# A change to a kernel

A Trainium2 kernel in Tile. Each change is traced through the code before it is run; then its result is given, and at the end why.

## The kernel

This version passes the check below. Parts that the changes do not touch are left out, as marked.

~~~python
import math
from contextlib import ExitStack
import concourse.bass as bass
import concourse.tile as tile
from concourse import mybir
from concourse.masks import make_identity
from concourse._compat import with_exitstack
F32 = mybir.dt.float32
F32R = mybir.dt.float32r
BF16 = mybir.dt.bfloat16
I32 = mybir.dt.int32
U32 = mybir.dt.uint32
AF = mybir.ActivationFunctionType
ALU = mybir.AluOpType
AX = mybir.AxisListType
ET = mybir.EngineType
PSUM = bass.MemoryType.PSUM
DRAM = bass.MemoryType.DRAM
P = 128
D = 256
KC = D // P
H = 8
C = D // H
NE = 8
EPS = 1e-5
# ... lines 26 to 40 left out
    (ps, pn), (fs, fn) = [list(d) for d in ap.ap]
    return bass.AP(tensor=ap.tensor, offset=ap.offset + fs * (fn - 1), ap=[[ps, pn], [-fs, fn]])
class InOrder:
    def __init__(self, tc, of):
        self.tc, self.of = tc, of
    def __getattr__(self, name):
# ... lines 47 to 49 left out
        if self.of is self.tc.nc or not callable(v):
            return v
        def issue(*args, **kw):
            w = v(*args, **kw)
            self.tc.keep_in_program_order(w)
            return w
        return issue
def in_turn(gens):
    gens = list(gens)
    while gens:
        gens = [g for g in gens if next(g, g) is not g]
@with_exitstack
def gps_kernel(ctx: ExitStack, tc: tile.TileContext, a: dict, out: bass.AP, dbg=None):
    nc = tc.nc
    x = a["x"]
    N = x.shape[0]
    E = a["src"].shape[0]
    NT = -(-N // P)
    NP = NT * P
    LAST = N - (NT - 1) * P
    EP = max(d for d in range(1, P + 1) if E % d == 0)
    EC = E // EP
    EPAD = -(-E // (8 * UB)) * 8 * UB
    EROW = EPAD // P
    NU = -(-E // UB) + NT - 1
    NG = -(-NU // GU)
    NU = NG * GU
    NU1 = -(-E // P) + NT - 1
    NGR = min(30, E // P // GB)
    NGB = NGR * GB
    PB = NGR // 2 * GB
    assert NGB == 2 * PB and PB <= P
    EW = -(-E // P) - NGB
    EM = P * EW
    NV = min(32, NT)
    ANS = NV << 20
    assert NT <= SB and EW + NGB <= EROW and EW >= KD
    def rows(t):
        return LAST if t == NT - 1 else P
    tb_groups = [range(t, min(t + 7, NT)) for t in range(0, NT, 7)]
    quads = [range(t, min(t + 4, NT)) for t in range(0, NT, 4)]
    const = ctx.enter_context(tc.tile_pool(name="const", bufs=1))
    dram = ctx.enter_context(tc.tile_pool(name="dram", bufs=1, space=DRAM))
    ident = const.tile([P, P], F32, name="ident")
    make_identity(nc, ident)
    iota2 = const.tile([P, 2 * P], F32, name="iota2")
    iota = iota2[:, :P]
    iota2b = const.tile([P, 2 * P], BF16, name="iota2b")
    iota_b = iota2b[:, :P]
    pcol = const.tile([P, 1], F32, name="pcol")
    tok = const.tile([P, NT], F32, name="tok")
    with tc.tile_pool(name="ints", bufs=1) as ints:
        iota_i = ints.tile([P, 2 * P], I32, name="iota_i")
        nc.gpsimd.iota(iota_i, pattern=[[1, 2 * P]], base=0, channel_multiplier=0)
        nc.vector.tensor_copy(iota2, iota_i)
        nc.vector.tensor_copy(iota2b, iota2)
        pcol_i = ints.tile([P, 1], I32, name="pcol_i")
# ... lines 107 to 125 left out
    for h in range(P // C):
        s = slice(h * C, (h + 1) * C)
        nc.vector.memset(blockmask[s, s], 1.0 / N)
    zacc = const.tile([P, XW], F32, name="zacc")
    nc.vector.memset(zacc, 0.0)
    dinv = const.tile([P, NT], F32, name="dinv")
# ... lines 132 to 138 left out
    xl_tab = dram.tile([NP, XW], F32, name="xl_tab")
    xr_tab = dram.tile([NP, 2 * D], F32, name="xr_tab")
# ... lines 141 to 143 left out
    row0_d = dram.tile([NP + P + 1, 1], F32, name="row0_d")
    def edges_of(d, s0, n):
        return view(edges_d, (d << 20) + s0 * P, [[SB * P, P], [P, n], [1, P]])
    def clear_edges():
        z = 448
        for d in range(NV):
            w = nc.sync.dma_start(
                view(edges_d, d << 20, [[SB * P, P], [z, NT * P // z], [1, z]]),
                zacc.bitcast(BF16)[:, :z].unsqueeze(1).to_broadcast([P, NT * P // z, z]),
            )
            tc.keep_in_program_order(w)
            yield
    clear = clear_edges()
    def some(gen, n):
        for _ in range(n):
            next(gen, None)
    def pin(w):
        tc.keep_in_program_order(w)
    def log_exp_tables():
        tc.keep_in_program_order(nc.scalar.preload_act_table_set("natural_log_exp_and_others"))
    def rsqrt(pool, v, tag):
        r, c = [pool.tile(list(v.shape), F32, tag=f"{tag}{i}", name=f"{tag}{i}") for i in "rc"]
        nc.scalar.activation(r, v, AF.Ln)
        nc.scalar.activation(r, r, AF.Exp, scale=-0.5)
        nc.vector.tensor_mul(c, r, r)
        nc.vector.tensor_mul(c, c, v)
        nc.vector.tensor_scalar(c, c, -0.5, 1.5, op0=ALU.mult, op1=ALU.add)
        nc.vector.tensor_mul(v, r, c)
    def layer_norm(pool, xs, outs, factors=None):
        for _ in layer_norm_pieces(pool, xs, outs, factors):
            pass
    def layer_norm_pieces(pool, xs, outs, factors=None):
        n = len(xs)
        mv = pool.tile([P, 7, 2], F32, tag="ln_mv", name="ln_mv")
        if factors:
            rstd, off = factors
        else:
            rstd = pool.tile([P, n], F32, tag=f"ln_rstd{n}", name="ln_rstd")
            off = pool.tile([P, n], F32, tag=f"ln_off{n}", name="ln_off")
        for i, xt in enumerate(xs):
            st = pool.tile([P, 6], F32, tag="ln_st", name="ln_st")
            nc.vector.bn_stats(out=st, in_=xt)
            nc.vector.bn_aggr(out=mv[:, i, :], in_=st)
            yield
        nc.vector.tensor_scalar(rstd, mv[:, :n, 1], EPS, None, op0=ALU.add)
        rsqrt(pool, rstd, f"ln_{n}")
        nc.vector.scalar_tensor_tensor(off, mv[:, :n, 0], -1.0, rstd, op0=ALU.mult, op1=ALU.mult)
        for i, (xt, ot) in enumerate(zip(xs, outs)):
            yield
            nc.scalar.activation(
                ot, xt, AF.Identity, bias=off[:, i : i + 1], scale=rstd[:, i : i + 1]
            )
    def transpose_in(psum, src, dst, bufs=2):
        pt = psum.tile([P, KC, P], F32, tag="tp", name="pt", bufs=bufs)
        for c in range(KC):
            nc.tensor.transpose(pt[:, c, :], src[:, c * P : (c + 1) * P], ident)
        nc.scalar.copy(dst, pt)
    def transposes(pool, psum, s, n, bufs):
        next(s["ln"], None)
        yield
        s["vT"] = vT = pool.tile([P, KC, 7, P], F32, tag="vT", name="vT")
        for i in range(n):
            next(s["ln"], None)
            transpose_in(psum, s["xr"][:, i, :], vT[:, :, i, :], bufs)
            yield
    def logits_of(pool, psum, psum1, s, n, w):
        lT = pool.tile([NE, 7, P], F32, tag="lT", name="lT")
        gs = psum1.tile([P, 7, NE], F32, tag="gs", name="gs")
        for i, m in ((0, min(4, n)), (4, n - 4)):
            if m > 0:
                ps = psum.tile([P, 4, P], F32, tag="o", name="ps_lT", bufs=3)
                mm(ps[:NE, :m, :], [(w[:, k, :], s["vT"][:, k, i : i + m, :]) for k in range(KC)])
                nc.scalar.copy(lT[:, i : i + m, :], ps[:NE, :m, :])
        yield
# ... lines 218 to 220 left out
    def run_stages(*stages):
        nonlocal nc
        nc = InOrder(tc, nc)
        ng = len(tb_groups)
        for k in range(ng + max(lag for _, lag in stages)):
            in_turn(stage(tb_groups[k - lag]) for stage, lag in stages if 0 <= k - lag < ng)
        nc = tc.nc
# ... lines 228 to 241 left out
    def load_tiles(dst, ap, grp, eng):
        n, t0 = len(grp), grp[0]
        whole = n if rows(grp[-1]) == P else n - 1
        if whole:
            eng.dma_start(dst[:, :whole, :], tiles(ap, t0, whole))
        if whole < n:
            nc.vector.memset(dst[:, whole, :], 0.0)
            eng.dma_start(dst[:LAST, whole, :], ap[(t0 + whole) * P : (t0 + whole) * P + LAST, :])
    def store_tiles(ap, src, grp, eng):
        n, t0 = len(grp), grp[0]
        whole = n if rows(grp[-1]) == P else n - 1
# ... lines 253 to 256 left out
    def mm(ps, pairs, pin=False):
        for i, (l, r) in enumerate(pairs):
            w = nc.tensor.matmul(ps, lhsT=l, rhs=r, start=i == 0, stop=i == len(pairs) - 1)
            if pin and i == 0:
                tc.keep_in_program_order(w)
# ... lines 262 to 285 left out
        nc.vector.tensor_reduce(cnt, gt, axis=AX.X, op=ALU.add)
        ps = psum.tile([1, 1], F32, name="oo_ps")
        nc.tensor.matmul(ps, lhsT=cnt, rhs=ones[:, 0:1], start=True, stop=True)
# ... lines 289 to 298 left out
        ps = psum.tile([P, 2, P], F32, tag="cs_ps", name="cs_ps")
# ... lines 300 to 307 left out
        slot = pool.tile([EP, EC], F32, tag="cs_slot", name="cs_slot")
# ... lines 309 to 357 left out
        ps = psum.tile([P, P], F32, tag="bs", name="bs_ps")
        nc.tensor.matmul(ps, lhsT=ones, rhs=dg, start=True, stop=True)
# ... lines 360 to 363 left out
        nc.vector.tensor_scalar(lt, ps, thr, None, op0=ALU.is_lt, op1=ALU.add, accum_out=k)
# ... lines 365 to 378 left out
        ps = psum.tile([P, P], F32, tag="bs", name="bs_ps2")
# ... lines 380 to 389 left out
        t0 = T("t0", [P, NT])
# ... lines 391 to 417 left out
        nc.vector.tensor_reduce(b, m, axis=AX.X, op=ALU.add)
        nc.vector.tensor_mul(m, m, dv.unsqueeze(1).to_broadcast([P, ng, NT]))
        t = T("t", [P, ng])
        nc.vector.tensor_reduce(t, m, axis=AX.X, op=ALU.add)
# ... lines 422 to 485 left out
        ps = psum.tile([P, P], F32, tag="cols", name="gb_ps")
# ... lines 487 to 499 left out
    def edge_rows(pool, psum, key, e_at):
# ... lines 501 to 520 left out
        ps = psum.tile([P, P], F32, tag="bs", name="er_ps")
# ... lines 522 to 525 left out
        ps = psum.tile([P, P], F32, tag="bs", name="er_ps2")
        nc.tensor.transpose(ps[:, 0:1], row[:, :P], ident[0:1, 0:1])
        first = pool.tile([P, 1], F32, name="er_first")
        nc.vector.tensor_copy(first, ps[:, 0:1])
        nc.vector.tensor_scalar(st, st, first, None, op0=ALU.max)
# ... lines 531 to 537 left out
        ps = psum.tile([P, P], F32, tag="bs", name="er_ps3")
# ... lines 539 to 543 left out
        nc.vector.tensor_scalar(vi, pos, first, None, op0=ALU.add)
# ... lines 545 to 587 left out
        ps = psum.tile([P, P], F32, tag="cols", name="mr_ps")
# ... lines 589 to 596 left out
        ps = psum.tile([P, P], F32, tag="cols", name="mr_ps2")
# ... lines 598 to 604 left out
        at = pool.tile([P, 2], F32, name="mr_at")
# ... lines 606 to 615 left out
        ps = psum.tile([P, P], F32, tag="cols", name="mr_ps3")
# ... lines 617 to 655 left out
    def gat_units(pool, psum, start):
# ... lines 657 to 664 left out
        last = pool.tile([1, NU], F32, name="gu_last")
# ... lines 666 to 669 left out
        nc.vector.tensor_scalar(unit_o, o, float(NT), None, op0=ALU.add)
# ... lines 671 to 716 left out
        ps = psum.tile([P, P], F32, tag="bs", name="ps_thr")
# ... lines 718 to 737 left out
    def gcn_units(pool, psum, start, e_src, e_dl, unit_b):
# ... lines 739 to 744 left out
        _, dl = local_dst(pool, b, got["dst"], P, "cu_dl", F32)
        to_columns(psum, dl, P, e_dl, nc.scalar.copy)
    with tc.tile_pool(name="ep", bufs=1) as ep, tc.tile_pool(name="eps", bufs=1, space=PSUM) as eps:
# ... lines 748 to 753 left out
        with tc.If(unsorted > 0):
            with tc.tile_pool(name="cs", bufs=1) as cs, tc.tile_pool(
# ... lines 756 to 758 left out
    with tc.tile_pool(name="p0", bufs=1) as p0, tc.tile_pool(name="p0w", bufs=2) as p0w, tc.tile_pool(
        name="ps0g", bufs=1, space=PSUM
    ) as ps0g:
        log_exp_tables()
        g_ps = [ps0g.tile([P, D + 1], F32, name=f"g_ps{c}") for c in range(KC)]
        with tc.tile_pool(name="ps0", bufs=2, space=PSUM) as ps0:
# ... lines 765 to 790 left out
            def project(grp):
# ... lines 792 to 819 left out
                ts = slice(t0 * P, (t0 + n) * P)
# ... lines 821 to 828 left out
            with tc.tile_pool(name="eq", bufs=1) as eq, tc.tile_pool(
# ... lines 830 to 845 left out
        ga.append(p0.tile([1, D + 1], F32, name="ga_row"))
        for c in range(KC):
            nc.vector.tensor_copy(ga[c][:, c * P :], g_ps[c][:, c * P :])
        with tc.tile_pool(name="ps0b", bufs=2, space=PSUM) as psb:
# ... lines 850 to 883 left out
            for c in range(KC):
                cs = slice(c * P, (c + 1) * P)
# ... lines 886 to 923 left out
    scatter = scatter_edges()
# ... lines 925 to 953 left out
    with tc.tile_pool(name="gatg", bufs=3) as gg, tc.tile_pool(name="gatw", bufs=2) as gw, tc.tile_pool(
# ... lines 955 to 1138 left out
        for _ in clear:
# ... lines 1140 to 1143 left out
    BK = 256
    REG0 = NP + BK
    NBK = (2 * N + NE * (BK - 1)) // BK
    XI = D + 2
    buf0 = dram.tile([NE * REG0 + BK, XI], F32, name="buf0")
    y_d = dram.tile([2 * NP, D], F32, name="y_d")
# ... lines 1150 to 1171 left out
    xp = nodes.enter_context(tc.tile_pool(name="xp", bufs=1))
    X = xp.tile([P, NT, D], F32, name="X")
# ... lines 1174 to 1177 left out
    xt = [X[:, t, :] for t in range(NT)]
# ... lines 1179 to 1183 left out
    m0p = m0_scope.enter_context(tc.tile_pool(name="m0", bufs=1))
# ... lines 1185 to 1189 left out
    with tc.tile_pool(name="m0g", bufs=2) as mg, tc.tile_pool(
        name="m0s", bufs=2, space=PSUM
    ) as ms, tc.tile_pool(name="m0t", bufs=1, space=PSUM) as ms1:
# ... lines 1193 to 1210 left out
        def add_layers(grp):
# ... lines 1212 to 1217 left out
            xg, ac, nT = X[:, gs_, :], accs[:, gs_, :], st0[t0]["nT"]
# ... lines 1219 to 1241 left out
        def normal0(grp):
# ... lines 1243 to 1245 left out
            ln = layer_norm_pieces(mg, [xt[t] for t in grp], [xr[:, i, :D] for i in range(n)])
# ... lines 1247 to 1252 left out
        def choose0(grp):
# ... lines 1254 to 1256 left out
            gs = yield from logits_of(mg, ms, ms1, s, n, wg)
            sc = mg.tile([P, 7, NE], F32, tag="sc", name="sc")
            nc.vector.tensor_add(sc[:, :n, :], gs[:, :n, :], bg.unsqueeze(1).to_broadcast([P, n, NE]))
# ... lines 1260 to 1269 left out
            for k in range(2):
                nc.vector.tensor_tensor(
                    hot[:, k, :n, :], io8.unsqueeze(1).to_broadcast([P, n, NE]),
                    idf[:, :n, k : k + 1].to_broadcast([P, n, NE]), op=ALU.is_equal,
                )
                if rows(grp[-1]) < P:
# ... lines 1276 to 1279 left out
            for _ in range(6):
                yield
            s.update(ct=places(ms1, mf, n), hot=hot)
        def place0(grp):
            n, t0 = len(grp), grp[0]
            s = st0.pop(t0)
            xr, ct, hot = s["xr"], s["ct"], s["hot"]
            place = mg.tile([P, 7, NE], F32, tag="place", name="place")
            nc.vector.tensor_add(place[:, :n, :], ct[:, :n, :], off0.unsqueeze(1).to_broadcast([P, n, NE]))
            nc.vector.tensor_add(off0, off0, ct[:, 7, :])
            slot = mg.tile([P, 2, 7], F32, tag="slot", name="slot")
            slot_i = mg.tile([P, 2, 7], I32, tag="slot_i", name="slot_i")
            nc.vector.tensor_mul(
                hot[:, :, :n, :], hot[:, :, :n, :], place[:, :n, :].unsqueeze(1).to_broadcast([P, 2, n, NE])
            )
            nc.vector.tensor_reduce(slot[:, :, :n], hot[:, :, :n, :], axis=AX.X, op=ALU.add)
            if rows(grp[-1]) < P:
                nc.vector.tensor_scalar(slot[:, :, n - 1], slot[:, :, n - 1], oob, None, op0=ALU.add)
            nc.vector.tensor_copy(slot_i[:, :, :n], slot[:, :, :n])
            some(scatter, 3)
            for i in range(n):
                for k in range(2):
                    w = nc.gpsimd.indirect_dma_start(
                        out=buf0, out_offset=bass.IndirectOffsetOnAxis(ap=slot_i[:, k, i : i + 1], axis=0),
# ... lines 1304 to 1308 left out
            yield
        run_stages((place0, 4), (add_layers, 0), (normal0, 1), (gate0, 2), (choose0, 3))
        nc.vector.tensor_scalar(off0, off0, 1.0, None, op0=ALU.add)
        nc.vector.tensor_copy(tail_r, off0[0:1, :])
        nc.vector.scalar_tensor_tensor(cnt, io8, -float(REG0), off0, op0=ALU.mult, op1=ALU.add)
# ... lines 1314 to 1319 left out
        nc.vector.tensor_tensor_scan(b1e, ones[:, :NE], nb, 0.0, op0=ALU.mult, op1=ALU.add)
        kio = mg.tile([P, NBK], F32, name="kio", bufs=1)
        nc.vector.tensor_copy(kio, iota2[:, :NBK])
        ge = mg.tile([P, NBK, NE], F32, name="ge", bufs=1)
        nc.vector.tensor_tensor(
            ge, b1e.unsqueeze(1).to_broadcast([P, NBK, NE]),
            kio.unsqueeze(2).to_broadcast([P, NBK, NE]), op=ALU.is_le,
        )
        nc.vector.tensor_reduce(ecol, ge, axis=AX.X, op=ALU.add)
        nc.vector.tensor_mul(ge, ge, nb.unsqueeze(1).to_broadcast([P, NBK, NE]))
        before = mg.tile([P, NBK], F32, name="before", bufs=1)
        nc.vector.tensor_reduce(before, ge, axis=AX.X, op=ALU.add)
        nc.vector.tensor_sub(before, kio, before)
        nc.vector.tensor_scalar_mul(before, before, float(BK))
        past = mg.tile([P, NBK], F32, name="past0", bufs=1)
        nc.vector.tensor_scalar(past, kio, b1e[:, NE - 1 :], None, op0=ALU.is_lt)
        nc.vector.tensor_mul(before, before, past)
        nc.vector.scalar_tensor_tensor(before, ecol, float(REG0), before, op0=ALU.mult, op1=ALU.add)
# ... lines 1338 to 1340 left out
        for e in range(NE):
# ... lines 1342 to 1348 left out
            tc.declare_no_dep(w.ins, group="rows0", reason="behind the rows of tokens")
            tc.add_to_no_dep_group("rows0", w.ins)
    sums_scope.close()
    with tc.tile_pool(name="m0b", bufs=2) as mb, tc.tile_pool(name="m0p", bufs=2, space=PSUM) as mp:
        def expert_in(k):
# ... lines 1354 to 1379 left out
            pt = mp.tile([P, KC, BK], F32, tag="xt", name="xbT")
# ... lines 1381 to 1388 left out
        def expert_hidden(s):
            h = mb.tile([P, FC0, BK], F32, tag="h0", name="h0")
            s["hs"] = hs_ = [mb.tile([P, FC0, BK], F32R, tag=f"hs{i}", name=f"hs{i}") for i in "hl"]
# ... lines 1392 to 1398 left out
            q = slice(0, FC0)
            split(hs_[0][:, q, :], hs_[1][:, q, :], h[:, q, :])
        def expert_out(s, k):
# ... lines 1402 to 1404 left out
            nc.vector.tensor_scalar(
                id_, xb[:, :, D + 1], ecol[:, k : k + 1], float(NP), op0=ALU.not_equal, op1=ALU.mult
            )
            nc.vector.tensor_add(id_i, id_, xb[:, :, D])
            for j in range(2):
                ps = mp.tile([P, D], F32, tag="y", name="ps_y")
                mm3(
                    ps,
                    [([v[:, f, j * P : (j + 1) * P] for v in s["hs"]], [w[:, f, :] for w in s["w2s"]]) for f in range(FC0)],
                )
                y = mb.tile([P, D], F32, tag="y0", name="y0", bufs=4)
                nc.vector.tensor_add(y, ps, s["b2"])
                w = nc.gpsimd.indirect_dma_start(
                    out=y_d, out_offset=bass.IndirectOffsetOnAxis(ap=id_i[:, j : j + 1], axis=0),
                    in_=y, in_offset=None, bounds_check=2 * NP - 1, oob_is_err=False,
                )
                tc.declare_no_dep(w.ins, group="y0", reason="each choice has a row of its own")
                tc.add_to_no_dep_group("y0", w.ins)
                anchor[:] = [w.ins]
        ex = {0: expert_in(0)}
# ... lines 1425 to 1437 stand in the diff
        nc.vector.tensor_scalar(dinv, deg, 1.0, None, op0=ALU.add)
        rsqrt(mb, dinv, "dinv_")
    m0_scope.close()
    F1 = a["gcn_W1"].shape[1]
    tabs = [dram.tile([NP, 3 * F1], BF16, name=f"gcn_tab{i}") for i in range(2)]
    with tc.tile_pool(name="p4", bufs=1) as p4:
        xT_scope = ExitStack()
        xT = xT_scope.enter_context(tc.tile_pool(name="xTp", bufs=1, side="right")).tile([P, KC, NP], F32, name="xT4")
        gw1 = load_w(p4, a["gcn_W1"], "gw1")
        gb1 = load_bc(p4, a["gcn_b1"], "gb1")
        gw2 = p4.tile([F1 + 1, D], F32, name="gw2")
        nc.sync.dma_start(gw2[:F1], a["gcn_W2"])
        nc.sync.dma_start(gw2[F1:], a["gcn_b2"].rearrange("(o n) -> o n", o=1))
        wkv = load_w(p4, a["wkv"], "wkv")
        bkv = load_bc(p4, a["bkv"], "bkv")
# ... lines 1453 to 1467 left out
        rstd2, off2 = [p4.tile([P, NT], F32, name=f"{v}2") for v in ("rstd", "off")]
        gacc = p4.tile([P, NT + 1, F1], F32, name="gacc")
        nc.vector.memset(gacc[:, NT, :], 0.0)
        h3 = p4.tile([P, NT, 3 * F1], BF16, name="h3")
        dinv2 = p4.tile([P, NT], F32, name="dinv2")
        nc.vector.tensor_mul(dinv2, dinv, dinv)
        sq = p4.tile([P, NT], F32, name="sq")
        nc.vector.reciprocal(sq, dinv)
        def start_sums():
            nc.vector.tensor_mul(
                gacc[:, :NT, :], gb1.unsqueeze(1).to_broadcast([P, NT, F1]), sq.unsqueeze(2).to_broadcast([P, NT, F1])
            )
        start_sums()
        def split3(pool, ts, v):
            n = v.shape[1]
            r = pool.tile([P, 7, F1], F32, tag="s3", name="s3", bufs=1)[:, :n, :]
            part = [h3[:, ts, k * F1 : (k + 1) * F1] for k in range(3)]
            nc.scalar.copy(part[0], v)
            nc.vector.tensor_sub(r, v, part[0])
            nc.vector.tensor_copy(part[1], r)
            nc.vector.tensor_sub(r, r, part[1])
            nc.vector.tensor_copy(part[2], r)
        for _ in scatter:
            pass
        CAP = max(1, math.ceil(1.25 * N / NE))
        CP = -(-CAP // P) * P
        buf1 = dram.tile([NE * CP, XI], F32, name="buf1")
        ybuf = dram.tile([NE * CP, D], F32, name="ybuf")
        noner = p4.tile([P, XI], F32, name="noner")
        nc.vector.memset(noner, 0.0)
        nc.vector.memset(noner[:, D : D + 1], FAR)
        for e in range(NE):
            nc.sync.dma_start(
# ... lines 1501 to 1596 stand in the diff
                nc.vector.memset(own[h * C % P : h * C % P + C, h // (H // KC), h : h + 1], 1.0)
            kvs, bkq = [], p4.tile([P, KC], F32, name="bkq")
            for c in range(KC):
                cs = slice(c * P, (c + 1) * P)
                sums = []
                for i in range(2):
                    t = mw.tile([P, H], F32, tag="t8", name="t8")
                    nc.vector.tensor_mul(t, kv_t[:, c, P + i * H : P + (i + 1) * H], own[:, c, :])
                    sm = mw.tile([P, 1], F32, tag=f"sm{i}", name=f"sm{i}")
                    nc.vector.tensor_reduce(sm, t, axis=AX.X, op=ALU.add)
                    sums.append(sm)
                dg = mw.tile([P, P], F32, tag="dg", name="dg", bufs=1)
                nc.vector.tensor_scalar(dg, ident, sums[1], None, op0=ALU.mult)
                ps = mps.tile([P, 2 * D], F32, tag="mm", name="ps_sv")
                mm(ps[:, :P], [(ones, dg)])
                kvm = mw.tile([P, P], F32, tag="kvm", name="kvm", bufs=1)
                nc.vector.tensor_mul(kvm, kv_t[:, c, :P], gv[:, cs])
                nc.vector.scalar_tensor_tensor(kvm, bv[:, cs], sums[0], kvm, op0=ALU.mult, op1=ALU.add)
                nc.vector.tensor_scalar(kvm, kvm, gk[:, c : c + 1], None, op0=ALU.mult)
                off = mw.tile([P, P], F32, tag="off", name="off", bufs=1)
                nc.vector.tensor_mul(off, ps[:, :P], gv[:, cs])
                nc.vector.scalar_tensor_tensor(off, bv[:, cs], float(N), off, op0=ALU.mult, op1=ALU.add)
                nc.vector.scalar_tensor_tensor(kvm, off, bk[:, c : c + 1], kvm, op0=ALU.mult, op1=ALU.add)
                nc.vector.tensor_mul(kvm, kvm, blockmask)
                ps = mps.tile([P, 2 * D], F32, tag="mm", name="ps_r")
                mm(ps[:, :D], [(kvm, wqT[:, c, :])])
                r = mw.tile([P, D], F32, name=f"rT{c}", bufs=1)
                nc.vector.tensor_copy(r, ps[:, :D])
                kvs.append(r)
                ps = mps.tile([P, 2 * D], F32, tag="mm", name="ps_bq")
                mm(ps[:, :1], [(kvm, bq1[:, c : c + 1])])
                nc.vector.tensor_copy(bkq[:, c : c + 1], ps[:, :1])
            m1 = p4.tile([P, KC, D], F32, name="m1")
            c1 = p4.tile([P, KC], F32, name="c1")
            for i in range(KC):
                cs = slice(i * P, (i + 1) * P)
                ps = mps.tile([P, 2 * D], F32, tag="mm", name="ps_m1")
                mm(ps[:, :D], [(kvs[c][:, cs], w1[:, c, :]) for c in range(KC)])
                nc.vector.tensor_add(m1[:, i, :], ps[:, :D], w1[:, i, :])
# ... lines 1636 to 1641 stand in the diff
            for t0 in range(0, NP, 2 * P):
                n = min(2 * P, NP - t0)
                hT = mw.tile([P, KC, 2 * P], F32, tag="hT4", name="hT4")
                for f in range(KC):
                    ps = mps.tile([P, 2 * P], F32, tag="mm", name="ps_g")
                    mm(
                        ps[:, :n],
                        [(m1[:, k, f * P : (f + 1) * P], xT[:, k, t0 : t0 + n]) for k in range(KC)],
                    )
                    nc.scalar.activation(hT[:, f, :n], ps[:, :n], AF.Gelu, bias=c1[:, f : f + 1])
                m = n // P
                ps = mps.tile([P, 2, D], F32, tag="mo", name="ps_mo")
                for j in range(m):
                    mm(ps[:, j, :], [(hT[:, f, j * P : (j + 1) * P], w2[:, f, :]) for f in range(KC)])
                xs = X[:, t0 // P : t0 // P + m, :]
                nc.vector.tensor_add(xs, xs, ps[:, :m, :])
                nc.vector.tensor_add(xs, xs, b2.unsqueeze(1).to_broadcast([P, m, D]))
        xT_scope.close()
        psc = psk_scope.enter_context(tc.tile_pool(name="psc", bufs=2, space=PSUM))
        p4c = psk_scope.enter_context(tc.tile_pool(name="p4c", bufs=1))
# ... lines 1662 to 1676 left out
        def gathered(i, g):
            s = []
            for u in range(g * GB, (g + 1) * GB):
                col = u // PB * P + u % PB
                hj = p4w.tile([P, 3, F1], BF16, tag="hj", name="hj", bufs=3 * GB)
                nc.gpsimd.indirect_dma_start(
                    out=hj.rearrange("p k f -> p (k f)"), out_offset=None, in_=tabs[i],
                    in_offset=bass.IndirectOffsetOnAxis(ap=e_src1[:, col : col + 1], axis=0),
# ... lines 1685 to 1687 left out
                s.append((hj, oh))
            return s
        def sum_blocks(ps, s, q):
            for j in range(2 * q, 2 * q + 2):
                hj, oh = s[j]
                for k in range(2):
                    for r in range(3):
                        w = nc.tensor.matmul(
                            ps[:, k, :], lhsT=oh[:, k * P : (k + 1) * P], rhs=hj[:, r, :],
                            start=j + k + r == 0, stop=j == GB - 1 and k + r == 3, skip_group_check=True,
# ... lines 1698 to 1700 left out
        def add_sums(row, i, ps):
# ... lines 1702 to 1705 left out
            acc_b = gacc[:, bass.ds(b, 2), :]
            pin(nc.vector.tensor_add(acc_b, acc_b, ps))
        def convolve(i):
            groups = {0: gathered(i, 0)}
            done = [None] * NV
            for d in range(NV + 2):
                if d < NV:
                    ps = psc.tile([P, 3, F1], F32, tag="ed", name="ps_ed")
                    if d < NGR:
                        psg_ = psc.tile([P, 2, F1], F32, tag="agg", name="ps_conv")
                    for q, (s0, n) in enumerate(thirds):
                        m = p4w.tile([P, SC, P], BF16, tag="em", name="em", bufs=4)
                        nc.sync.dma_start(m[:, :n, :], edges_of(d, s0, n))
                        for j in range(n):
                            w = nc.tensor.matmul(
                                ps.rearrange("p k f -> p (k f)"), lhsT=m[:, j, :], rhs=h3[:, s0 + j, :],
# ... lines 1722 to 1728 left out
                if 1 <= d <= NV:
                    t = p4w.tile([P, F1], F32, tag="et", name="et")
                    pin(nc.vector.tensor_reduce(t, done[d - 1].rearrange("p k f -> p f k"), axis=AX.X, op=ALU.add))
                    t3 = p4w.tile([P, 3, F1], BF16, tag="et3", name="et3")
# ... lines 1733 to 1736 left out
                    psr = psc.tile([P, 2, F1], F32, tag="own", name="ps_own")
                    for k in range(2):
                        mm(psr[:, k, :], [(whose[:, d - 1, k * P : (k + 1) * P], t3[:, q, :]) for q in range(3)], pin=True)
# ... lines 1740 to 1744 left out
                if d < NGR:
                    add_sums(blk_b1, d, psg_)
                    groups.pop(d)
# ... lines 1748 to 1750 left out
        for grp in tb_groups:
            t0, n = grp[0], len(grp)
            t1 = t0 + n
            ts = slice(t0, t1)
            hs = p4w.tile([P, 7, F1], F32, tag="hs2", name="hs2", bufs=1)[:, :n, :]
            nc.vector.scalar_tensor_tensor(
                hs, gacc[:, ts, :], 0.0, dinv2[:, ts].unsqueeze(2).to_broadcast([P, n, F1]), op0=ALU.max, op1=ALU.mult,
            )
            split3(p4w, ts, hs)
            nc.sync.dma_start(tabs[1][t0 * P : t1 * P, :].rearrange("(t p) f -> p t f", p=P), h3[:, ts, :])
            nc.scalar.copy(gacc[:, ts, :], hs)
        convolve(1)
        psk_scope.close()
        with tc.tile_pool(name="bd", bufs=1) as bd, tc.tile_pool(name="bds", bufs=1, space=PSUM) as bds:
            tot = bd.tile([P, 1], F32, name="bd_tot")
            nc.vector.tensor_reduce(tot, over, axis=AX.X, op=ALU.add)
# ... lines 1767 to 1773 left out
        with tc.If(bad > 0):
            NC1 = -(-NU1 // P) * P
            start_sums()
            for grp in tb_groups:
                t0, n = grp[0], len(grp)
                ts = slice(t0, t0 + n)
                nc.sync.dma_start(h3[:, ts, :], tabs[0][t0 * P : (t0 + n) * P, :].rearrange("(t p) f -> p t f", p=P))
                for k in range(3):
                    nc.vector.tensor_add(gacc[:, ts, :], gacc[:, ts, :], h3[:, ts, k * F1 : (k + 1) * F1])
            with tc.tile_pool(name="gu", bufs=1) as gu, tc.tile_pool(name="guw", bufs=2) as guw, tc.tile_pool(
                name="gus", bufs=1, space=PSUM
            ) as gus, tc.tile_pool(name="guc", bufs=2, space=PSUM) as guc:
# ... lines 1786 to 1789 left out
                def convolve_all(i):
                    for u in range(NU1):
# ... lines 1792 to 1795 left out
                        hj = guw.tile([P, 3, F1], BF16, tag="hj", name="hj_u", bufs=4)
                        nc.gpsimd.indirect_dma_start(
                            out=hj.rearrange("p k f -> p (k f)"), out_offset=None, in_=tabs[i],
                            in_offset=bass.IndirectOffsetOnAxis(ap=u_src[:, u : u + 1], axis=0),
# ... lines 1800 to 1802 left out
                        ps = guc.tile([P, F1], F32, tag="agg", name="ps_u")
                        mm(ps, [(oh, hj[:, q, :]) for q in range(3)])
                        acc_b = gacc[:, bass.ds(b, 1), :].rearrange("p o f -> p (o f)")
                        nc.vector.tensor_add(acc_b, acc_b, ps)
                convolve_all(0)
                ga = gacc[:, :NT, :]
                nc.vector.scalar_tensor_tensor(
                    ga, ga, 0.0, dinv2.unsqueeze(2).to_broadcast([P, NT, F1]), op0=ALU.max, op1=ALU.mult
                )
                for grp in tb_groups:
                    ts = slice(grp[0], grp[0] + len(grp))
# ... lines 1814 to 1817 left out
        FC = FF // P
        with tc.tile_pool(name="g5", bufs=2) as g5, tc.tile_pool(name="g5s", bufs=2, space=PSUM) as s5, tc.tile_pool(
            name="g5t", bufs=1, space=PSUM
        ) as s51:
# ... lines 1822 to 1857 left out
            def normal(grp):
# ... lines 1859 to 1862 left out
                ln = layer_norm_pieces(g5, [xt[t] for t in grp], [xr[:, i, :D] for i in range(n)])
# ... lines 1864 to 1936 left out
    with tc.tile_pool(name="p5", bufs=2) as p5, tc.tile_pool(name="ps5", bufs=2, space=PSUM) as ps5:
        b1 = p5.tile([P, NE, FC], F32, name="fb1", bufs=1)
        nc.sync.dma_start(b1, a["F1_b1"])
        HB = 4 * P
# ... lines 1941 to 1970 left out
        def hidden1(e, w, s, n):
            s["hs"] = hh = [p5.tile([P, FC, HB], F32R, tag=f"hs5{i}", name=f"hs5{i}", bufs=1) for i in "hl"]
# ... lines 1973 to 2018 left out
    with tc.tile_pool(name="fx", bufs=2) as fx, tc.tile_pool(name="fxs", bufs=1, space=PSUM) as fxs:
        tot = fx.tile([P, 1], F32, name="fx_tot")
        nc.vector.tensor_reduce(tot, odd, axis=AX.X, op=ALU.add)
        ps = fxs.tile([1, 1], F32, name="fx_ps")
        nc.tensor.matmul(ps, lhsT=tot, rhs=ones[:, 0:1], start=True, stop=True)
        nc.vector.tensor_copy(nodd, ps)
        some = nc.values_load(
# ... lines 2026 to 2103 left out
~~~

## The check

Each version is built for the chip and then run in the instruction-level simulator with its race detector on. The run must end, and the outputs must be finite and agree with the reference within bounds. A version can fail by a data race, a semaphore race, a deadlock, NaN or inf, wrong values, a read of memory that it has not written, or a refusal by the build. The simulator fills memory that was never written with NaN and refuses most reads of bytes that still belong to an earlier tile. Tile gives a tile its slot at its first write; tiles of one tag take their slots in the order in which the code first writes them, while other ready work may be reordered; a deadlock over slots is found when the kernel is built. The race detector takes semaphore waits and drains, with what follows from them, as order. Queue order serves between TensorE's matmuls and transposes, except in the row-tile case below; on another engine it does not order a compute instruction's write after an earlier compute instruction's read, whatever the distance. It also counts as data races, when nothing orders them, two engines on one PSUM bank and 32-partition quadrant, reads included; two matmuls from different row tiles of one tiling mode into one bank and quadrant; and two Pool instructions in which different Q7 cores both read or both write the same 16 partitions, the cores being counted from each operand's start partition. A wait on an engine's compute instruction covers its earlier compute instructions. Most reads of SBUF or PSUM bytes last written under another tensor's name are refused, padding included.

## Change 1, to the kernel above

~~~diff
--- before.py
+++ after.py
@@ -1425,13 +1425,13 @@
         with tc.tile_pool(name="cu", bufs=1) as cu, tc.tile_pool(name="cus", bufs=1, space=PSUM) as cus:
             gcn_blocks(cu, cus, e_src1, e_dl1, blk_b1, over[:, 1:2])
             matrix_rows(cu, cus, deg, row_b1, over[:, 2:3])
-        some(scatter, 24)
+        some(scatter, 8)
         for k in range(NBK + 1):
             if k < NBK:
                 expert_hidden(ex[k])
             if k + 1 < NBK:
                 ex[k + 1] = expert_in(k + 1)
-            some(scatter, 4)
+            some(scatter, 4 if k < NBK - 6 else 1)
             if k > 0:
                 expert_out(ex.pop(k - 1), k - 1)
         log_exp_tables()
@@ -1501,96 +1501,124 @@
                 buf1[e * CP : (e + 1) * CP, :].rearrange("(j p) d -> p j d", p=P),
                 noner.unsqueeze(1).to_broadcast([P, CP // P, XI]),
             )
-        with tc.tile_pool(name="p4a", bufs=2) as p4a, tc.tile_pool(name="ps4a", bufs=2, space=PSUM) as ps4:
-            def normalise(grp):
-                n, t0 = len(grp), grp[0]
-                xg = X[:, t0 : t0 + n, :]
-                for k in range(2):
-                    y = p4a.tile([P, 7, D], F32, tag="y", name="y4")
-                    load_tiles(y, y_d[k * NP : k * NP + N, :], grp, nc.sync)
-                    nc.vector.tensor_add(xg, xg, y[:, :n, :])
-                xn = p4a.tile([P, 7, D], F32, tag="xn", name="xn4")
-                layer_norm(
-                    p4a, [xt[t] for t in grp], [xn[:, i, :] for i in range(n)],
-                    (rstd2[:, t0 : t0 + n], off2[:, t0 : t0 + n]),
-                )
-                return xn
-            def project1(grp, xn):
-                n, t0 = len(grp), grp[0]
-                ts = slice(t0, t0 + n)
-                ps = ps4.tile([P, 7, F1], F32, tag="h1", name="ps_h1")
-                for i in range(n + 1):
-                    if i < n:
-                        transpose_in(ps4, xn[:, i, :], xT[:, :, (t0 + i) * P : (t0 + i + 1) * P])
-                    if i:
-                        tcol = slice((t0 + i - 1) * P, (t0 + i) * P)
-                        mm(ps[:, i - 1, :], [(xT[:, k, tcol], gw1[:, k, :]) for k in range(KC)])
-                hs = p4a.tile([P, 7, F1], F32, tag="hs", name="hs")[:, :n, :]
-                tc.keep_in_program_order(
-                    nc.vector.tensor_mul(hs, ps[:, :n, :], dinv[:, ts].unsqueeze(2).to_broadcast([P, n, F1]))
-                )
-                split3(p4a, ts, hs)
-                nc.sync.dma_start(tabs[0][t0 * P : (t0 + n) * P, :].rearrange("(t p) f -> p t f", p=P), h3[:, ts, :])
-                nc.vector.tensor_add(gacc[:, ts, :], gacc[:, ts, :], hs)
-            xn = normalise(tb_groups[0])
-            for grp, after in zip(tb_groups, tb_groups[1:] + [None]):
-                nxt = normalise(after) if after else None
-                project1(grp, xn)
-                xn = nxt
-        with tc.tile_pool(name="mw", bufs=2) as mw, tc.tile_pool(name="msk", bufs=1, space=PSUM) as msk, tc.tile_pool(
-            name="mps", bufs=3, space=PSUM
-        ) as mps:
+        with tc.tile_pool(name="kvm", bufs=2) as mw:
             for v in [wkv[:, k, :] for k in range(KC)] + [bkv]:
                 vh = v.rearrange("p (h c) -> p h c", c=C)
                 mean = mw.tile([P, 2 * H], F32, tag="mean", name="mean")
                 nc.vector.tensor_reduce(mean, vh, axis=AX.X, op=ALU.add)
                 nc.vector.tensor_scalar_mul(mean, mean, 1.0 / C)
                 nc.vector.tensor_sub(vh, vh, mean.unsqueeze(2).to_broadcast([P, 2 * H, C]))
+        with tc.tile_pool(name="msk", bufs=1, space=PSUM) as msk:
             kv_t = msk.tile([P, KC, P + 2 * H], F32, name="kv_t")
-            nc.vector.tensor_scalar(rstd2, rstd2, 1.0, None, op0=ALU.add)
-            for t0 in range(0, NT, 2):
-                n = min(2, NT - t0)
-                kv = mw.tile([P, 2, 2 * D], F32, tag="kv", name="kv")
-                for i in range(n):
-                    tcol = slice((t0 + i) * P, (t0 + i + 1) * P)
-                    ps = mps.tile([P, 2 * D], F32, tag="mm", name="ps_kv")
-                    mm(ps, [(xT[:, k, tcol], wkv[:, k, :]) for k in range(KC)])
-                    nc.vector.tensor_add(kv[:, i, :], ps, bkv)
-                var = mw.tile([P, 2, 2 * H], F32, tag="var", name="var")
-                for i in range(n):
-                    sqr = mw.tile([P, 2 * D], F32, tag="sqr", name="sqr", bufs=1)
-                    nc.scalar.activation(sqr, kv[:, i, :], AF.Square)
-                    nc.vector.tensor_reduce(
-                        var[:, i, :], sqr.rearrange("p (h c) -> p h c", c=C), axis=AX.X, op=ALU.add
+            with tc.tile_pool(name="p4a", bufs=2) as p4a, tc.tile_pool(name="ps4a", bufs=2, space=PSUM) as ps4:
+                ys, lns = {}, {}
+                def results_in(q):
+                    if q and q[0] not in ys:
+                        ys[q[0]] = []
+                        for k in range(2):
+                            y = p4a.tile([P, 4, D], F32, tag="y", name="y4", bufs=4)
+                            load_tiles(y, y_d[k * NP : k * NP + N, :], q, nc.sync)
+                            ys[q[0]].append(y)
+                def normalise(grp):
+                    n, t0 = len(grp), grp[0]
+                    ts = slice(t0, t0 + n)
+                    for q in (grp[:4], grp[4:]):
+                        if q:
+                            results_in(q)
+                            qs = slice(q[0], q[-1] + 1)
+                            for y in ys.pop(q[0]):
+                                nc.vector.tensor_add(X[:, qs, :], X[:, qs, :], y[:, : len(q), :])
+                                yield
+                            after = min(q[-1] + 1 + (3 if q[0] == t0 else 4), NT)
+                            results_in(range(q[-1] + 1, after))
+                    xn = []
+                    outs = (xn.append(p4a.tile([P, D], F32, tag="xn", name="xn4", bufs=3)) or xn[-1] for _ in grp)
+                    ln = layer_norm_pieces(p4a, [xt[t] for t in grp], outs, (rstd2[:, ts], off2[:, ts]))
+                    lns[t0] = xn, ln
+                    for _ in range(n + 1):
+                        next(ln)
+                        yield
+                def project1(grp):
+                    n, t0 = len(grp), grp[0]
+                    ts = slice(t0, t0 + n)
+                    xn, ln = lns.pop(t0)
+                    next(ln, None)
+                    ps = ps4.tile([P, 7, F1], F32, tag="h1", name="ps_h1")
+                    for i in range(n + 1):
+                        next(ln, None)
+                        if i < n:
+                            transpose_in(ps4, xn[i], xT[:, :, (t0 + i) * P : (t0 + i + 1) * P])
+                        if i:
+                            tcol = slice((t0 + i - 1) * P, (t0 + i) * P)
+                            mm(ps[:, i - 1, :], [(xT[:, k, tcol], gw1[:, k, :]) for k in range(KC)])
+                        yield
+                    nc.vector.tensor_scalar(rstd2[:, ts], rstd2[:, ts], 1.0, None, op0=ALU.add)
+                    hs = p4a.tile([P, 7, F1], F32, tag="hs", name="hs", bufs=1)[:, :n, :]
+                    nc.vector.tensor_mul(hs, ps[:, :n, :], dinv[:, ts].unsqueeze(2).to_broadcast([P, n, F1]))
+                    split3(p4a, ts, hs)
+                    nc.sync.dma_start(tabs[0][t0 * P : (t0 + n) * P, :].rearrange("(t p) f -> p t f", p=P), h3[:, ts, :])
+                    nc.vector.tensor_add(gacc[:, ts, :], gacc[:, ts, :], hs)
+                ready, summed = [], []
+                def scaled(kv, var, both, i, t):
+                    vx = p4a.tile([P, KC, P + H], F32, tag="vx", name="vx")
+                    nc.vector.tensor_mul(
+                        vx[:, :, :P].rearrange("p k (h c) -> p k h c", c=C),
+                        kv[:, i, D:].rearrange("p (k h c) -> p k h c", k=KC, c=C),
+                        both[:, i, :].rearrange("p (k h) -> p k h", k=KC).unsqueeze(3).to_broadcast([P, KC, H // KC, C]),
                     )
-                nc.vector.tensor_scalar(var[:, :n, :], var[:, :n, :], 1.0 / C, EPS, op0=ALU.mult, op1=ALU.add)
-                rsqrt(mw, var[:, :n, :], f"var{n}_")
-                both = mw.tile([P, 2, H], F32, tag="both", name="both")
-                nc.vector.tensor_mul(both[:, :n, :], var[:, :n, :H], var[:, :n, H:])
-                vx = mw.tile([P, 2, KC, P + H], F32, tag="vx", name="vx")
-                for i in range(n):
-                    t = t0 + i
+                    nc.scalar.copy(vx[:, :, P:], var[:, i : i + 1, :H].to_broadcast([P, KC, H]))
                     nc.scalar.activation(
                         xt[t], xt[t], AF.Identity, bias=off2[:, t : t + 1], scale=rstd2[:, t : t + 1]
                     )
-                    r = rows(t0 + i)
-                    nc.vector.tensor_mul(
-                        vx[:, i, :, :P].rearrange("p k (h c) -> p k h c", c=C),
-                        kv[:, i, D:].rearrange("p (k h c) -> p k h c", k=KC, c=C),
-                        both[:, i, :].rearrange("p (k h) -> p k h", k=KC).unsqueeze(3).to_broadcast([P, KC, H // KC, C]),
-                    )
-                    nc.scalar.copy(vx[:, i, :, P:], var[:, i : i + 1, :H].to_broadcast([P, KC, H]))
+                    summed.append((kv, var, vx, i, t))
+                def sum_kv(kv, var, vx, i, t):
+                    r = rows(t)
                     for c in range(KC):
                         cs = slice(c * P, (c + 1) * P)
-                        first, last = t0 + i + c == 0, t0 + i == NT - 1 and c == KC - 1
                         nc.tensor.matmul(
-                            kv_t[:, c, : P + H], lhsT=kv[:r, i, cs], rhs=vx[:r, i, c, :],
-                            start=first, stop=False, skip_group_check=True,
+                            kv_t[:, c, : P + H], lhsT=kv[:r, i, cs], rhs=vx[:r, c, :],
+                            start=t + c == 0, stop=False, skip_group_check=True,
                         )
                         nc.tensor.matmul(
                             kv_t[:, c, P + H :], lhsT=kv[:r, i, D + c * P : D + (c + 1) * P], rhs=var[:r, i, H:],
-                            start=False, stop=last, skip_group_check=True,
+                            start=False, stop=t == NT - 1 and c == KC - 1, skip_group_check=True,
                         )
+                def next_sums():
+                    if summed:
+                        sum_kv(*summed.pop(0))
+                    if ready:
+                        scaled(*ready.pop(0))
+                def keys_values(grp):
+                    n, t0 = len(grp), grp[0]
+                    for q in range(0, n, 3):
+                        m = min(3, n - q)
+                        kv = p4a.tile([P, 3, 2 * D], F32, tag="kv", name="kv")
+                        var = p4a.tile([P, 3, 2 * H], F32, tag="var", name="var")
+                        both = p4a.tile([P, 3, H], F32, tag="both", name="both")
+                        for i in range(m):
+                            tcol = slice((t0 + q + i) * P, (t0 + q + i + 1) * P)
+                            ps = ps4.tile([P, 2 * D], F32, tag="mm", name="ps_kv")
+                            mm(ps, [(xT[:, k, tcol], wkv[:, k, :]) for k in range(KC)])
+                            nc.vector.tensor_add(kv[:, i, :], ps, bkv)
+                            sqr = p4a.tile([P, 2 * D], F32, tag="sqr", name="sqr", bufs=1)
+                            nc.scalar.activation(sqr, kv[:, i, :], AF.Square)
+                            next_sums()
+                            nc.vector.tensor_reduce(
+                                var[:, i, :], sqr.rearrange("p (h c) -> p h c", c=C), axis=AX.X, op=ALU.add
+                            )
+                            yield
+                        nc.vector.tensor_scalar(var[:, :m, :], var[:, :m, :], 1.0 / C, EPS, op0=ALU.mult, op1=ALU.add)
+                        rsqrt(p4a, var[:, :m, :], f"var{m}_")
+                        nc.vector.tensor_mul(both[:, :m, :], var[:, :m, :H], var[:, :m, H:])
+                        ready.extend((kv, var, both, i, t0 + q + i) for i in range(m))
+                    if t0 + n == NT:
+                        while ready or summed:
+                            next_sums()
+                            yield
+                run_stages((normalise, 0), (project1, 1), (keys_values, 2))
+            fold_scope = ExitStack()
+            mw = fold_scope.enter_context(tc.tile_pool(name="mw", bufs=2))
+            mps = fold_scope.enter_context(tc.tile_pool(name="mps", bufs=3, space=PSUM))
             own = mw.tile([P, KC, H], F32, name="own", bufs=1)
             nc.vector.memset(own, 0.0)
             for h in range(H):
@@ -1636,6 +1664,7 @@
                 ps = mps.tile([P, 2 * D], F32, tag="mm", name="ps_c1")
                 mm(ps[:, :1], [(w1[:, c, cs], bkq[:, c : c + 1]) for c in range(KC)])
                 nc.vector.tensor_add(c1[:, i : i + 1], ps[:, :1], b1[:, i : i + 1])
+            fold_scope.close()
         psk_scope = ExitStack()
         p4w = psk_scope.enter_context(tc.tile_pool(name="p4w", bufs=2))
         with tc.tile_pool(name="mg", bufs=2) as mw, tc.tile_pool(name="mgs", bufs=2, space=PSUM) as mps:
~~~

### Trace

1. The diff, hunk by hunk.
 - Hunk 1 changes `some(scatter, 24)` to 8, and `some(scatter, 4)` to 4 or 1 by `k < NBK - 6`.
 - Hunk 2 moves the mean removal of `wkv` and `bkv` ahead, under a pool `kvm`. It opens `msk` with `kv_t` earlier. It turns normalisation, projection and key/value sums into three generators under `run_stages`, with SBUF tags `y` (4 slots), `xn` (3), `hs` (1), `kv`, `var`, `both`, `vx` (2 each) and `sqr` (1), and PSUM tags `h1`, `tp`, `mm` (2 each). `rstd2` gains its 1.0 per group. A `fold_scope` holds `mw` and `mps`.
 - Hunk 3 closes `fold_scope`.

2. Scatter counts. Does a step get lost? `for _ in scatter: pass` still stands before the new block and exhausts the generator, so only the placing of steps changes. The body of `scatter_edges` is left out.

3. PSUM banks. `kv_t` is 2 × 144 × 4 = 1152 bytes, one bank. `tp` is 1024 bytes and `mm` 2048 bytes, one bank each per slot. `h1` is one output of 7·F1 words; it was one tile of the same shape before. With `h1` in one bank that makes 1 + 2 + 2 + 2 = 7 of 8. Later `mps` has 3 slots of one bank beside `kv_t`, four in all. `ps4` and `p4a` have closed by then, and `fold_scope.close()` stands before `msk` closes, so nesting holds.

4. SBUF. `p4a` holds roughly y 16 KiB, xn 3, kv 12, vx 2.1, sqr 2, plus small tiles. Before it held y 14 and xn 14, plus `hs` twice. Growth is a few KiB and the full total cannot be formed from the printed lines.

5. `y` tiles. For a group of seven, `results_in` takes quads of 4 and 3. After the first quad, `after` = q[-1]+1+3, which is exactly the rest of the group; after the second, +4, the next group's first quad. Keys agree with `ys.pop(q[0])`. Each prefetch follows the adds of the previous quad, so two quads use four slots and the reused slot's reader is already issued. At the end `after` is clipped to NT and an empty range is skipped.

6. `xn` tiles: does `xn[i]` exist and hold data when transposed? `layer_norm_pieces` yields seven times in its first loop. The eighth `next` computes rstd and off, draws `xn[0]` and yields before writing. `project1` first calls `next`, writing `xn[0]`. Then at i = 0 it writes `xn[1]` and transposes `xn[0]`. At i = 2 it writes `xn[3]`, whose slot was `xn[0]`'s, transposed at i = 0. At i = 5 it writes `xn[6]`. At i = 6 the generator is done and `None` returns. Closed by the order of these lines.

7. `rstd2`. Could the 1.0 be added before a normalisation reads it? The last activation with `rstd2[:, ts]` runs at i = 5, and the add stands after the loop in the same `project1`. `scaled` uses it from lag 2 on, one round later. Values agree with the old code.

8. `sum_kv` accumulation. First flag: `start=t + c == 0`, only on the first matmul in the bank; it clears the bits for the whole bank across the written quadrants, so the later regions overwrite first and then add, as the Trainium skill's PSUM page states. `sum_kv` is called in tile order, and the last stop is at NT-1, c = KC-1. The tail loop drains `ready` and `summed` for the last group. Numbers close.

9. Slots of `vx`. `next_sums` pops a sum before it calls `scaled`, so at most one older `vx` awaits its matmul. Two slots suffice.

10. Slots of `kv`: two, from the pool's `bufs=2`, with no override at the tile. Does every old `kv` see its last reader before the third tile's first write? Take group 0 with n = 7: triples A (3), B (3), C (1).
 - During A: `ready` and `summed` are empty, so `next_sums` does nothing. Then `ready` = A0, A1, A2.
 - During B: i = 0 scales A0; i = 1 sums A0 and scales A1; i = 2 sums A1 and scales A2. Then `ready` = B0, B1, B2 and `summed` = A2.
 - C, i = 0: `nc.vector.tensor_add(kv[:, i, :], ps, bkv)` needs A's slot. The remaining reader of A is the PE sum of A2, issued later in the text, but on another engine. Its inputs (`vx`, `kv` and `var` of A2) were written earlier. If order is kept per engine, PE can reach it and the slot frees.
 - Then `next_sums` sums A2 and scales B0. After C, `ready` = B1, B2, C0 and `summed` = B0.

11. Next group, triple A', i = 0. Slots hold B and C. The first write of the new `kv` is again the Vector `tensor_add`, before `next_sums()`. B still has unissued readers: `scaled` of B1 (in the `next_sums` of this very trip) and of B2 (next trip), each a `nc.vector.tensor_mul` reading `kv[:, i, D:]`, plus the sums of B0, B1 and B2. C also still has C0 to come. So neither slot can be released before Vector instructions that stand after the `tensor_add`.

12. Could those Vector reads move ahead? `run_stages` sets `nc = InOrder(tc, nc)`, and each issued instruction is passed to `self.tc.keep_in_program_order(w)`. The Vector `tensor_mul` of `scaled` is therefore held behind the `tensor_add`. The `tensor_add` waits for a slot that the `tensor_mul` must free. That is a cycle on a single engine. The wrapper's lines 47 to 49 are left out; the visible class is there to apply that order to engine calls.

13. Is a second group certain? NT is not printed. The groups are cut by seven, and the stages with lags presuppose several; any NT above 7 reaches A' in the second group.

14. Other tags at A'. `var` is written after `next_sums`, but B1 still needs B's `var` in `sum_kv`, and B2 in `scaled` and `sum_kv`, so with two slots it has the same shortage. `both` is first written after the third trip, when B2 has been scaled, so it is not short.

15. Weighing. Shapes, PSUM and values hold on the printed lines. The `kv` ring needs three live tiles (B, C, A') and has two, with the freeing reads pinned behind the blocked write. The forecast is a slot deadlock found at build; the residual doubt is how strictly the unseen order helper acts.

Verdict before the run: it deadlocks (chance of passing: 13 in 100).

### Result

The version deadlocked.

~~~text
DeadlockException: Deadlock detected!
Tile y4_38083 (needed by I-38084, InstDMACopy from kernel.py::246) is waiting for a slot of tag 'y' of pool 'p4a' (bufs=4); all of that tag's slots are held by y4_37827, y4_38016, y4_38018, y4_38081.
Tile kv_37974 (needed by I-37980, InstTensorTensor from kernel.py::53) is waiting for a slot of tag 'kv' (without tag= or offset=, a tile's tag is its name) of pool 'p4a' (bufs=2); all of that tag's slots are held by kv_37811, kv_37900.
If the tiles on a line above must be live at the same time, raise bufs= for their tag or give some of them another tag.
  line 2129, in kernel: with tile.TileContext(nc) as tc:
~~~

## Trying a fix

Step 11 found it, with step 12's pinning: `kv_37811` is B, `kv_37900` C, `kv_37974` A', and I-37980 the blocked `tensor_add`. The `y4_38083` line follows: `y4_37827`'s add stands behind I-37980. Draining each group also cures step 14's `var` without more SBUF.

~~~diff
--- before.py
+++ after.py
@@ -1612,8 +1612,7 @@
                         nc.vector.tensor_mul(both[:, :m, :], var[:, :m, :H], var[:, :m, H:])
                         ready.extend((kv, var, both, i, t0 + q + i) for i in range(m))
-                    if t0 + n == NT:
-                        while ready or summed:
-                            next_sums()
-                            yield
+                    while ready or summed:
+                        next_sums()
+                        yield
                 run_stages((normalise, 0), (project1, 1), (keys_values, 2))
             fold_scope = ExitStack()
~~~

Four drain calls after C finish B0 to C0, so A' and B' find `kv` and `var` slots whose readers are all issued. C' then waits only for the PE sum of A'2, as C did in the first group, where it got its slot. No space is added, and tile order into `kv_t` is unchanged. A group of seven takes 11 steps, within `normalise`'s 12. SBUF totals and the left-out scatter remain the residual risk. Chance of passing: 84 in 100.

The patched version passed the check.

The pass confirms the slot count: draining after each group cures the deadlock and covers `var`, with both rings still at two slots. The patched version was not run on a chip. It gives up the overlap of the scaling of B1, B2 and C0, and of the sums of B0 to C0, with the next group's `keys_values` trips; B0 was already scaled in C's trip. By the slot count, C0 need not have been drained so early. A third slot for `kv` and `var` is another place to mend, untested.

## Why change 1 failed

A tile's slot is freed only after all its readers, and a blocked write that program order puts ahead of one of them on the same engine can never get it. This follows from the check's slot rule with `InOrder`, and the build message shows it. Before the change, each pass of the `t0` loop issued all readers of its `kv`, so none stood behind a later tile's first write.

On a chip. The build stops while the instructions are being ordered, so no program exists and nothing reaches a chip.

The trace in hindsight. The forecast was right, and steps 10 to 12 decided it. Step 12 is too wide where it says that each issued instruction is passed to `keep_in_program_order`: the message places the `y` DMA at kernel.py::246, in `load_tiles`, and not at the wrapper's line 53. The Vector calls that the cycle rests on do go through the wrapper. Step 12 rested on left-out wrapper lines and step 13 on an unprinted NT; the message, blocking a `kv` tile beyond the two held ones at an InstTensorTensor issued through the wrapper, bears out the order on the Vector calls and, with step 10, the second group. The message does not name step 14's `var`; its shortage is inferred from the same order. The `y` wait in the message does not contradict step 5, whose ring runs short only once Vector is already blocked. Step 3's one-bank `h1` and step 4's unformed total were assumptions when the build stopped at the slots; the patched version, which adds no space, passed, so the pools fit.

To carry over. When a change defers a tile's readers into a queue drained in later trips, under an order kept per engine, count, at each new tile's first write, the older tiles of its tag that still have a reader which cannot run before that write. The tag needs at least one slot more than that count.
